# A change to a kernel

A Trainium2 kernel in raw Bass for eight cores. Each change is traced through the code before it is run; then its result is given, and at the end why.

## The inputs

From the reference program:

~~~python
kernel_name = 'mk_conv_seq_d2_conv_nchw192_9d1003'
~~~

The reference program's inputs, by name, type and shape, before any split over the cores:

~~~text
x: float32 [4, 192, 128, 128]
L0_conv_g1: float32 [192]
L0_conv_b1: float32 [192]
L0_conv_w_qkv: float32 [576, 192, 1, 1]
L0_conv_w_dw: float32 [576, 1, 3, 3]
L0_conv_temp: float32 [6, 1, 1]
L0_conv_w_head: float32 [6, 6, 3, 3]
L0_conv_w_proj: float32 [192, 192, 1, 1]
L0_conv_g2: float32 [192]
L0_conv_b2: float32 [192]
L0_conv_w_fc1: float32 [384, 192]
L0_conv_b_fc1: float32 [384]
L0_conv_w_fc2: float32 [192, 384]
L0_conv_b_fc2: float32 [192]
L0_conv_w_sa: float32 [1, 192, 3, 3]
L0_conv_b_sa: float32 [1]
L1_conv_ln_w: float32 [192]
L1_conv_ln_b: float32 [192]
L1_conv_in_proj_w: float32 [384, 192]
L1_conv_conv_w: float32 [192, 1, 3, 3]
L1_conv_conv_b: float32 [192]
L1_conv_x_proj_w: float32 [4, 20, 192]
L1_conv_dt_proj_w: float32 [4, 192, 12]
L1_conv_dt_proj_b: float32 [4, 192]
L1_conv_A_log: float32 [4, 192, 4]
L1_conv_Ds: float32 [4, 192]
L1_conv_out_norm_w: float32 [192]
L1_conv_out_norm_b: float32 [192]
L1_conv_out_proj_w: float32 [192, 192]
~~~

## The kernel

This version passes the check below. Parts that the changes do not touch are left out, as marked.

~~~python
import concourse.bass as bass
from concourse import mybir
from contextlib import ExitStack
import numpy as np
FP32 = mybir.dt.float32
BF16 = mybir.dt.bfloat16
FP32R = mybir.dt.float32r
ALU = mybir.AluOpType
ACT = mybir.ActivationFunctionType
AXX = mybir.AxisListType.X
B, C, HH, WW = 1, 192, 128, 128
CORES, IMAGES = 8, 4
L = HH * WW
P = 96
ROWS = 4
NPX = ROWS * WW
CHUNKS = HH // ROWS
# ... lines 18 to 23 left out
class Chunk:
    def __init__(self, b, j, i):
# ... lines 26 to 36 left out
        self.is_convolved = self.is_real or self.is_last
    def back(self, k):
        return Chunk(self.b, self.j, self.i - k)
# ... lines 40 to 52 left out
def attention_statistics(nc, d):
    with ExitStack() as ctx:
        def sb(name, shape, dt=FP32):
            return ctx.enter_context(nc.sbuf_tensor("a_" + name, shape, dt))
# ... lines 57 to 61 left out
        def sem(name):
            sems.append(nc.alloc_semaphore("a_" + name))
            return sems[-1]
# ... lines 65 to 67 left out
        ident = sb("ident", [P, P])
        ln_gb = sb("ln_gb", [P, 2, 2])
# ... lines 70 to 85 left out
        raw = [sb(f"raw{p}", [P, 4, ROWS + 2, WW + 2]) for p in range(2)]
        v_raw = [sb(f"v_raw{p}", [P, 2, NPX]) for p in range(2)]
        zeros = sb("zeros", [P, WW])
        prod = [sb(f"prod{i}", [P, ROWS, WW]) for i in range(PRODS)]
        qc = [sb(f"qc{p}", [P, 2, ROWS, WW]) for p in range(2)]
        kc = [sb(f"kc{p}", [P, 2, ROWS, WW]) for p in range(2)]
        k_squares = sb("k_squares", [P, ROWS, WW])
        k_sums = sb("k_sums", [P, 2, CHUNKS + 1])
        k_sum = sb("k_sum", [P, 2])
        qkt = sb("qkt", [128, ROWS, 2, 2, P])
# ... lines 96 to 111 left out
        acc_ps = [ps(f"acc_ps{h}", [P, ROWS, WW]) for h in range(3)]
# ... lines 113 to 143 left out
        raw_ready = sem("raw_ready")
        conv_seq = sem("conv_seq")
# ... lines 146 to 156 left out
        VTAPS, PTAPS, PSUMS, TURNS = 27, 9, 8, 4
        loads = [(ident, d["ident"][0:P, 0:P]), (wdw, d["wdw"]), (ln_gb, d["ln1_gb"]), (wqkv, d["wqkv"])]
# ... lines 159 to 165 left out
        def _(sp):
# ... lines 167 to 173 left out
            def store_v(k):
                sp.wait_ge(qkv_evac, k.q * 6 + 6)
                px = bass.ds((k.s * ROWS + 1) * WW, NPX)
# ... lines 177 to 201 left out
            for dst, src in loads:
# ... lines 203 to 217 left out
        def _(pool):
# ... lines 219 to 225 left out
            for p in range(2):
                nc.gpsimd.memset(raw[p][:, :, :, 0:1], 0.0)
                last = nc.gpsimd.memset(raw[p][:, :, :, WW + 1:WW + 2], 0.0)
# ... lines 229 to 240 left out
            def start(b):
                pool.wait_ge(zero_row_ready, 1)
                pool.wait_ge(img_done, b)
                clear(raw[0][:, :, 0:2, 1:WW + 1])
# ... lines 245 to 254 left out
            def step(k):
                if isinstance(k.j, int) and k.s == CHUNKS + 2:
                    pool.wait_ge(conv_seq, k.back(3).c * VTAPS)
                    pool.wait_ge(prod_ready, k.back(3).c * PTAPS)
                    clear(raw[0][:, :, 2:3, 1:WW + 1])
# ... lines 260 to 263 left out
                if k.back(3).is_convolved:
# ... lines 265 to 268 left out
        def _(dve):
            dve.wait_ge(bias_ready, 1)
            nc.vector.tensor_copy(qkv_bias[:], acc_ps[0][:, 0, 0:6]).then_inc(bias_taken, 1)
            def conv(k, lo, hi):
                if lo == 0:
                    dve.wait_ge(raw_ready, k.c + 1)
# ... lines 275 to 278 left out
                for t in range(lo, hi):
                    dy, dx = TAPS[t]
                    for n, (src, out) in enumerate(tiles):
                        window = raw[k.p][:, src, dy:dy + ROWS, dx:dx + WW]
                        w = wdw[:, src, t:t + 1]
                        if k.c or t:
                            dve.wait_ge(conv_seq, k.c * VTAPS + 3 * (t - 1) + n + 1)
                        if t == 0:
                            ins = nc.vector.tensor_scalar(acc_ps[n][:], window, w, None, ALU.mult)
                        else:
                            ins = nc.vector.scalar_tensor_tensor(out if t == 8 else acc_ps[n][:], window, w,
                                                                 acc_ps[n][:], ALU.mult, ALU.add)
                        ins.then_inc(conv_seq, 1)
# ... lines 292 to 296 left out
            def normalize(k):
# ... lines 298 to 302 left out
                for h in range(2):
                    last = nc.vector.scalar_tensor_tensor(x1[k.p][:, h], xc[k.p][:, h], ln_gb[:, h, 0:1], stat_ps[:],
                                                          ALU.mult, ALU.mult)
                last.then_inc(x1_ready, 1)
            def step(k):
# ... lines 308 to 310 left out
                if older.is_convolved:
# ... lines 312 to 314 left out
                if older.is_convolved:
                    conv(older, 6, 9)
            def prepare_head():
                dve.wait_ge(end_loaded, DMA * len(end_loads))
                for dx in range(3):
                    nc.vector.tensor_tensor(head_w[:, :, 3 * dx:3 * dx + 3, :], head_w[:, :, 3 * dx:3 * dx + 3, :],
                                            head_mask[:], ALU.mult).then_inc(v_prep, 1)
# ... lines 322 to 329 left out
            def end(b):
# ... lines 331 to 340 left out
                eye = ident[:].unsqueeze(1).broadcast_to([P, 2, P])
                after(link(nc.vector.reduce_sum(k_sum[:], k_sums[:], axis=AXX)))
                for h in range(2):
                    last = nc.vector.tensor_scalar(dk[:, h], ident[0:P, :], k_sum[:, h:h + 1], None, ALU.mult)
                link(last)
                dq_done = link(nc.vector.tensor_tensor(dq[:], gram_ps[:, :, 0:P], eye, ALU.mult))
# ... lines 347 to 364 left out
                for h in range(2):
                    last = nc.vector.tensor_scalar(gs[:, h], gs[:, h], nqs[:, h:h + 1], temp[:, h:h + 1],
                                                   ALU.mult, ALU.mult)
                k = link(last)
                after(k)
                k = link(nc.vector.tensor_tensor(s_pad[:, :, 1:HD + 1], gs[:], nks[:], ALU.mult))
# ... lines 371 to 373 left out
                link(nc.vector.tensor_scalar(mx[:], mx[:], -1.0, None, ALU.mult))
# ... lines 375 to 377 left out
                for h in range(2):
                    for j in range(3):
                        r = slice(32 * j, 32 * j + 32)
                        last = nc.vector.tensor_scalar(attn_bd[r, h, r], ex[r, h], sm[r, h:h + 1], None, ALU.mult)
# ... lines 382 to 388 left out
        def _(act):
            act.wait_ge(w_ready, 1)
            act.wait_ge(w_loaded, DMA * len(loads))
# ... lines 392 to 401 left out
            def rows_above(k):
# ... lines 403 to 405 left out
                act.wait_ge(conv_seq, k.back(1).c * VTAPS)
                act.wait_ge(prod_ready, k.back(1).c * PTAPS)
                act.wait_ge(raw_ready, k.c)
                nc.scalar.copy(raw[k.p][:, :, 0:2, 1:WW + 1],
                               raw[1 - k.p][:, :, ROWS:ROWS + 2, 1:WW + 1]).then_inc(carried, 1)
                if k.is_last:
                    act.wait_ge(zeros_ready, k.b * 2 + 2)
                    act.wait_ge(carried, (k.b + 1) * CHUNKS)
                    act.sem_inc(raw_ready, 1)
            def take_qkv(k, t):
                act.wait_ge(qkv_ready, k.q * 6 + t + 1)
                if t < 4:
                    nc.scalar.activation(raw[k.p][:, t, 2:ROWS + 2, 1:WW + 1],
# ... lines 419 to 424 left out
                if t == 3:
                    act.wait_ge(qkv_evac, k.q * 6 + 4)
                    act.wait_ge(carried, k.c)
                    act.sem_inc(raw_ready, 1)
# ... lines 429 to 433 left out
            def product(k, t):
                if t == 0:
                    act.wait_ge(raw_ready, k.c + 1)
# ... lines 437 to 440 left out
                nc.scalar.activation(prod[(k.c * PTAPS + t) % PRODS][:], raw[k.p][:, 1, dy:dy + ROWS, dx:dx + WW], ACT.Identity,
                                     scale=wdw[:, 1, t:t + 1], bias=consts[:, 1:2]).then_inc(prod_ready, 1)
            def square_k(k):
                act.wait_ge(conv_seq, (k.c + 1) * VTAPS)
                rows = slice(1 if k.is_first else 0, 1 if k.is_last else ROWS)
# ... lines 446 to 453 left out
            def step(k):
                newer, older, oldest = k.back(2), k.back(3), k.back(4)
                def products(lo, hi):
                    for n in range(lo, hi):
                        if older.is_convolved:
# ... lines 459 to 462 left out
                def turned_rows(i, of_k):
                    if oldest.is_convolved:
# ... lines 465 to 468 left out
                if newer.is_convolved:
# ... lines 470 to 488 left out
                if oldest.is_convolved:
# ... lines 490 to 504 left out
        def _(pe):
            pe.wait_ge(w_ready, 1)
            pe.wait_ge(w_loaded, DMA * len(loads))
            for t in range(6):
                for h in range(2):
                    last = nc.tensor.matmul(acc_ps[0][:, 0, t:t + 1], wqkv[:, h, t * P:(t + 1) * P], ln_gb[:, h, 1:2],
                                            start=(h == 0), stop=(h == 1))
            last.then_inc(bias_ready, 1)
            def turn(k, i, of_k):
                if of_k or i:
                    pe.wait_ge(conv_seq, (k.c + 1) * VTAPS)
                else:
                    pe.wait_ge(add_seq, (k.c + 1) * PSUMS)
                    pe.wait_ge(conv_seq, (k.c + 1) * VTAPS)
                pe.wait_ge(turn_evac, k.c * TURNS + 2 * i + of_k)
                source = kc if of_k else qc
                for r in range(2):
                    for h in range(2):
                        last = nc.tensor.transpose(turn_ps[:, r, h], source[k.p][:, h, 2 * i + r], ident[:])
                last.then_inc(turned, 1)
            def gram(k):
                pe.wait_ge(turn_evac, (k.c + 1) * TURNS)
                rows = range(1 if k.is_first else 0, 1 if k.is_last else ROWS)
# ... lines 528 to 548 left out
            def step(k):
# ... lines 550 to 554 left out
                def turn_rows(i, of_k):
                    if oldest.is_convolved:
# ... lines 557 to 567 left out
                if oldest.is_convolved:
# ... lines 569 to 589 left out
def attention_and_mlp(nc, d):
    with ExitStack() as ctx:
        def sb(name, shape, dt=FP32):
            return ctx.enter_context(nc.sbuf_tensor("b_" + name, shape, dt))
# ... lines 594 to 598 left out
        def sem(name):
            sems.append(nc.alloc_semaphore("b_" + name))
            return sems[-1]
        VTAPS, IN_DMAS = 18, 3
        mean_w = sb("mean_w", [P, P])
        ln_gb = sb("ln_gb", [P, 2, 2])
# ... lines 605 to 617 left out
        raw = [sb(f"raw{p}", [P, 2, ROWS + 2, WW + 2]) for p in range(2)]
        v = [sb(f"v{p}", [P, 2, ROWS, WW]) for p in range(2)]
# ... lines 620 to 635 left out
        acc_ps = [ps(f"acc_ps{h}", [P, ROWS, WW]) for h in range(2)]
# ... lines 637 to 648 left out
        conv_seq = sem("conv_seq")
# ... lines 650 to 673 left out
        loads = [(ln_gb, d["ln2_gb"]), (ln1_gb, d["ln1_gb"]), (w1, d["w1"]), (b1, d["b1"]), (w2, d["w2"]), (b2, d["b2"]), (wsa, d["wsa"]), (wdw, d["wdw"])]
# ... lines 675 to 685 left out
            def back(self, k):
                return Turn(self.j, self.i - k, self.b)
# ... lines 688 to 702 left out
        def _(sp):
            def load(b, s, p, waits=True):
# ... lines 705 to 708 left out
                rows = bass.ds(s * NPX, (ROWS + 2) * WW)
                for h in range(2):
                    sp.dma_start(raw[p][:, h, :, 1:WW + 1],
# ... lines 712 to 718 left out
            def store_taps(b, s, p):
                sp.wait_ge(taps_copied, b * CHUNKS + s + 1)
                sp.dma_start(planes[b, :, bass.ds(s * ROWS + 1, ROWS), 1:WW + 1],
# ... lines 722 to 750 left out
            for dst, src in loads:
# ... lines 752 to 766 left out
        def _(pool):
# ... lines 768 to 770 left out
            for p in range(2):
                nc.gpsimd.memset(raw[p][:, :, :, 0:1], 0.0)
                nc.gpsimd.memset(raw[p][:, :, :, WW + 1:WW + 2], 0.0)
# ... lines 774 to 808 left out
        def _(dve):
            dve.wait_ge(w_loaded, DMA * len(loads))
# ... lines 811 to 813 left out
            for h in range(2):
                last = nc.vector.tensor_scalar(w1[:, h], w1[:, h], ln_gb[:, h, 0:1], None, ALU.mult)
# ... lines 816 to 838 left out
            def normalize(k):
# ... lines 840 to 844 left out
                nc.vector.tensor_tensor(xg[k.p][:], xn[k.p][:], r, ALU.mult).then_inc(xg_done, 1)
            def conv(k, lo, hi):
                if not k.is_real:
                    return
                for t in range(lo, hi):
                    dy, dx = TAPS[t]
                    for h in range(2):
                        window = raw[k.p][:, h, dy:dy + ROWS, dx:dx + WW]
                        w = wdw[:, 4 + h, t:t + 1]
                        if k.q or t:
                            dve.wait_ge(conv_seq, k.q * VTAPS + 2 * (t - 1) + h + 1)
                        if t == 0:
                            dve.wait_ge(xv_loaded[k.p], (k.pairs + 1) * IN_DMAS * DMA)
                            ins = nc.vector.tensor_scalar(acc_ps[h][:], window, w, None, ALU.mult)
                        else:
                            if t == 8 and k.q >= 2:
                                dve.wait_ge(o_ready, k.q - 1)
                            ins = nc.vector.scalar_tensor_tensor(v[k.p][:, h] if t == 8 else acc_ps[h][:], window, w,
                                                                 acc_ps[h][:], ALU.mult, ALU.add)
                        ins.then_inc(conv_seq, 1)
# ... lines 865 to 884 left out
        def _(act):
            act.wait_ge(w_ready, 1)
            act.wait_ge(w_loaded, DMA * len(loads))
# ... lines 888 to 937 left out
        def _(pe):
            pe.wait_ge(w_ready, 1)
            pe.wait_ge(w_loaded, DMA * len(loads))
            for t in range(3):
                for h in range(2):
                    last = nc.tensor.matmul(mlp_ps[0][:, t:t + 1], w1[:, h, 128 * t:128 * t + 128], ln_gb[:, h, 1:2],
# ... lines 944 to 964 left out
            def attend(k):
                pe.wait_ge(mt_loaded, (k.b + 1) * DMA)
                pe.wait_ge(conv_seq, (k.q + 1) * VTAPS)
# ... lines 968 to 1010 left out
DIRS, RANK, STATES = 4, 12, 4
NDT, NBC = DIRS * RANK, DIRS * 2 * STATES
def gate_and_scan_inputs(nc, d):
    with ExitStack() as ctx:
        def sb(name, shape, dt=FP32):
            return ctx.enter_context(nc.sbuf_tensor("c_" + name, shape, dt))
        def ps(name, shape):
            return ctx.enter_context(nc.psum_tensor("c_" + name, shape, FP32))
        sems = []
        ctx.callback(nc.all_engine_barrier)
        ctx.callback(nc.clear_and_free_semaphores, sems)
        def sem(name):
            sems.append(nc.alloc_semaphore("c_" + name))
            return sems[-1]
        mean_w = sb("mean_w", [P, P])
        ones = sb("ones", [P, P])
        ln_gb = sb("ln_gb", [P, 2, 2])
        w_in = sb("w_in", [P, 2, 2 * C])
        cw = sb("cw", [P, 2, 9])
        cb = sb("cb", [P, 2])
        w_x = sb("w_x", [P, 2, NDT + NBC])
        b_sa = sb("b_sa", [P, 1])
        consts = sb("consts", [P, 2])
        b_half = sb("b_half", [P, 1])
        bias_in = sb("bias_in", [P, 4])
        x2 = [sb(f"x2{p}", [P, 2, NPX]) for p in range(2)]
        y = [sb(f"y{p}", [P, 2, NPX]) for p in range(2)]
        taps = [sb(f"taps{p}", [P, NPX]) for p in range(2)]
        gate = sb("gate", [P, NPX])
        x4 = [sb(f"x4{p}", [P, 2, NPX]) for p in range(2)]
        xn = [sb(f"xn{p}", [P, 2, NPX]) for p in range(2)]
        xg = [sb(f"xg{p}", [P, 2, NPX]) for p in range(2)]
        x4_sum = sb("x4_sum", [P, NPX])
        sq = sb("sq", [P, 2, NPX])
        sq_sum = sb("sq_sum", [P, NPX])
        prod = [sb(f"prod{p}", [P, 2, ROWS, WW]) for p in range(2)]
# ... lines 1047 to 1052 stand in the diff
        xd = [sb(f"xd{p}", [NDT + NBC, NPX]) for p in range(2)]
        u_back = [sb(f"u_back{p}", [P, ROWS, WW]) for p in range(2)]
        gate_ps = ps("gate_ps", [P, NPX])
        mean_ps = ps("mean_ps", [P, NPX])
        stat_ps = ps("stat_ps", [P, NPX])
        xz_ps = [ps(f"xz_ps{t}", [P, NPX]) for t in range(2)]
        acc_ps = [ps(f"acc_ps{h}", [P, ROWS, WW]) for h in range(2)]
        xd_ps = ps("xd_ps", [P, NPX])
        w_loaded = sem("w_loaded")
        w_ready = sem("w_ready")
        in_loaded = [sem(f"in_loaded{p}") for p in range(2)]
        x4_stored = [sem(f"x4_stored{p}") for p in range(2)]
        z_stored = [sem(f"z_stored{p}") for p in range(2)]
        u_stored = [sem(f"u_stored{p}") for p in range(2)]
        bias_ready = sem("bias_ready")
        w_folded = sem("w_folded")
        x4_summed = sem("x4_summed")
        sq_summed = sem("sq_summed")
        prod_ready = sem("prod_ready")
        tail_added = sem("tail_added")
        gate_sum = sem("gate_sum")
        tanh_ready = sem("tanh_ready")
        gate_ready = sem("gate_ready")
        gated = sem("gated")
        x4_ready = sem("x4_ready")
        mu_ready = sem("mu_ready")
        xc_ready = sem("xc_ready")
        sq_ready = sem("sq_ready")
        var_ready = sem("var_ready")
        ln_done = sem("ln_done")
        r_ready = sem("r_ready")
        xg_ready = sem("xg_ready")
        xz_ready = sem("xz_ready")
        x_evac = sem("x_evac")
        z_ready = sem("z_ready")
        zero_row_ready = sem("zero_row_ready")
        zeros_ready = sem("zeros_ready")
        carried = sem("carried")
        raw_ready = sem("raw_ready")
        conv_seq = sem("conv_seq")
        u_ready = sem("u_ready")
        u_turned = sem("u_turned")
        xd_ready = sem("xd_ready")
# ... lines 1096 to 1102 stand in the diff
        def projected(q):
            return 4 * min(q, OWN) + 2 * max(q - OWN, 0)
        block = ctx.enter_context(nc.Block())
        @block.sync
        def _(sp):
            for dst, src in loads:
                sp.dma_start(dst[:], src).then_inc(w_loaded, DMA)
            def load(k, waits=True):
                b, s, p = k.b, k.s, k.p
                if waits:
                    sp.wait_ge(x4_ready, k.q - 1)
                    sp.wait_ge(gate_sum, k.q - 1)
                px = bass.ds(s * NPX, NPX)
                for dy in range(3):
                    view = d["planes"][b, 3 * dy * PLANE:3 * dy * PLANE + 3 * (PLANE + 1)].rearrange("(t n) -> t n", t=3)
                    rows = view[:, bass.ds((s * ROWS + dy) * (WW + 2), ROWS * (WW + 2))]
                    rows = rows.rearrange("t (r c) -> t r c", c=WW + 2)[:, :, 0:WW]
                    sp.dma_start(taps[p][3 * dy:3 * dy + 3, :].rearrange("t (r w) -> t r w", w=WW),
                                 rows).then_inc(in_loaded[p], DMA)
                sp.dma_start(y[p][:], yv[b, :, :, px]).then_inc(in_loaded[p], DMA)
                sp.dma_start(x2[p][:], x2v[b, :, :, px]).then_inc(in_loaded[p], DMA)
            def store_x4(k):
                sp.wait_ge(x4_ready, k.q + 1)
                sp.dma_start(x4v[k.b, :, :, bass.ds(k.s * NPX, NPX)], x4[k.p][:]).then_inc(x4_stored[k.p], DMA)
            def store_z(k):
                sp.wait_ge(z_ready, k.q * 2 + 2)
                sp.dma_start(zv[k.b, :, :, bass.ds(k.s * NPX, NPX)], sz[k.p][:]).then_inc(z_stored[k.p], DMA)
            def store_u(k):
                lo, hi = 1 if k.is_first else 0, 1 if k.is_last else ROWS
                b, p = k.b, k.p
                sp.wait_ge(u_ready, k.c + 1)
                px = bass.ds(k.s * NPX + (lo - 1) * WW, (hi - lo) * WW)
                own = slice(lo * WW, hi * WW)
                sp.dma_start(uv[b, :, :, px], u[p][:, :, lo:hi, :].rearrange("p h r w -> p h (r w)")).then_inc(u_stored[p], DMA)
                sp.wait_ge(u_turned, k.c + 1)
                last = L - (k.s * NPX + (lo - 1) * WW)
                sp.dma_start(d["u_reversed"][:, last - (hi - lo) * WW:last],
                             u_back[p][LANES - P:P, ROWS - hi:ROWS - lo, :].rearrange("c r w -> c (r w)")).then_inc(u_stored[p], DMA)
                sp.wait_ge(xd_evac, k.c + 1)
                sp.dma_start(d["dts"][:, b, :, px], xd[p][0:NDT, own]).then_inc(u_stored[p], DMA)
                sp.dma_start(d["bc"][:, b, :, px], xd[p][NDT:NDT + NBC, own]).then_inc(u_stored[p], DMA)
            def step(k, following=None):
                if k.is_real:
                    if k.s < OWN:
# ... lines 1147 to 1149 left out
                if 0 <= k.back(2).s < OWN:
                    store_z(k.back(2))
                if k.back(5).is_convolved:
                    store_u(k.back(5))
            def image(b, more):
                for i in range(6):
                    step(Chunk(b, 0, i), Chunk(b, 0, i + 2))
                for j in range(3, CHUNKS // 2 - 1):
                    step(Chunk(b, j, 0), Chunk(b, j, 2))
                    step(Chunk(b, j, 1), Chunk(b, j, 3))
                for i in range(2):
                    step(Chunk(b, 0, CHUNKS - 2 + i), Chunk(b + 1, 0, i) if more else None)
                for i in range(LATE + 1):
                    step(Chunk(b, 0, CHUNKS + i))
            sp.wait_ge(w_ready, 1)
            for i in range(2):
                load(Chunk(0, 0, i), waits=False)
            image(0, False)
            for p in range(2):
                sp.wait_ge(x4_stored[p], DMA * OWN // 2)
                sp.wait_ge(z_stored[p], DMA * OWN // 2)
                sp.wait_ge(u_stored[p], DMA * U_DMAS * B * (CHUNKS // 2 + 1 - p))
        @block.gpsimd
        def _(pool):
            nc.gpsimd.memset(mean_w[:], 1.0 / C)
            nc.gpsimd.memset(ones[:], 1.0)
            for p in range(2):
                nc.gpsimd.memset(taps[p][:], 0.0)
            nc.gpsimd.memset(consts[:, 0:1], LN_EPS)
            nc.gpsimd.memset(consts[:, 1:2], 0.0)
            nc.gpsimd.memset(zeros[:], 0.0).then_inc(zero_row_ready, 1)
            for p in range(2):
                nc.gpsimd.memset(raw[p][:, :, :, 0:1], 0.0)
                last = nc.gpsimd.memset(raw[p][:, :, :, WW + 1:WW + 2], 0.0)
            last.then_inc(w_ready, 1)
            def clear(rows):
                z = zeros[:, None, None, :].to_broadcast(rows.shape)
                nc.gpsimd.tensor_tensor(rows, z, z, ALU.add).then_inc(zeros_ready, 1)
            def add_last_tap(k):
                pool.wait_ge(prod_ready, k.c + 1)
                pool.wait_ge(conv_seq, k.c * VTAPS + VTAPS)
                nc.gpsimd.tensor_tensor(acc[k.p][:], acc[k.p][:], prod[k.p][:], ALU.add).then_inc(tail_added, 1)
            def turn_u(k):
                pool.wait_ge(u_ready, k.c + 1)
                pool.wait_ge(u_stored[k.p], k.c_pairs * U_DMAS * DMA)
                nc.gpsimd.tensor_copy(u_back[k.p][:].rearrange("c r w -> c (r w)")[:, ::-1],
                                      u[k.p][:, 1].rearrange("c r w -> c (r w)")).then_inc(u_turned, 1)
            def sum_squares(k):
                pool.wait_ge(sq_ready, k.q + 1)
                pool.wait_ge(var_ready, k.q)
                nc.gpsimd.tensor_tensor(sq_sum[:], sq[:, 0], sq[:, 1], ALU.add).then_inc(sq_summed, 1)
            def times_gate(k):
                pool.wait_ge(gate_ready, k.q + 1)
                pool.wait_ge(in_loaded[k.p], (k.pairs + 1) * IN_DMAS * DMA)
                g = gate[:].unsqueeze(1).broadcast_to([P, 2, NPX])
                nc.gpsimd.tensor_tensor(y[k.p][:], y[k.p][:], g, ALU.mult).then_inc(gated, 1)
            def add_gated(k):
                pool.wait_ge(x4_stored[k.p], min(k.pairs, OWN // 2) * DMA)
                if k.q >= 2:
                    pool.wait_ge(xc_ready, k.q - 1)
                pool.wait_ge(gated, k.q + 1)
                nc.gpsimd.tensor_tensor(x4[k.p][:], x2[k.p][:], y[k.p][:], ALU.add).then_inc(x4_ready, 1)
                pool.wait_ge(x4_ready, k.q + 1)
                pool.wait_ge(mu_ready, k.q)
                nc.gpsimd.tensor_tensor(x4_sum[:], x4[k.p][:, 0], x4[k.p][:, 1], ALU.add).then_inc(x4_summed, 1)
            def step(k):
                if k.is_first:
                    pool.wait_ge(zero_row_ready, 1)
                    pool.wait_ge(conv_seq, k.c * VTAPS)
                    pool.wait_ge(prod_ready, k.c)
                    clear(raw[0][:, :, 0:2, 1:WW + 1])
                if isinstance(k.j, int) and k.s == CHUNKS + 2:
                    pool.wait_ge(conv_seq, k.back(3).c * VTAPS)
                    pool.wait_ge(prod_ready, k.back(3).c)
                    clear(raw[0][:, :, 2:3, 1:WW + 1])
                if k.back(4).is_convolved:
                    add_last_tap(k.back(4))
                if k.is_real:
                    times_gate(k)
                if k.back(1).is_real:
                    sum_squares(k.back(1))
                if k.is_real:
                    add_gated(k)
                if k.back(5).is_convolved:
                    turn_u(k.back(5))
            image_loop(pool, step, LATE + 1)
        @block.vector
        def _(dve):
            dve.wait_ge(w_loaded, DMA * len(loads))
            dve.wait_ge(w_ready, 1)
            dve.wait_ge(bias_ready, 1)
# ... lines 1241 to 1246 stand in the diff
                for i in range(lo, hi):
# ... lines 1248 to 1253 stand in the diff
                        dve.wait_ge(conv_seq, k.c * VTAPS + i - 1)
                    if t == 0:
                        ins = nc.vector.tensor_scalar(acc_ps[h][:], window, w, None, ALU.mult)
                    elif t < 7:
                        ins = nc.vector.scalar_tensor_tensor(acc_ps[h][:], window, w, acc_ps[h][:], ALU.mult, ALU.add)
                    else:
                        if h == 0 and k.c >= 2:
                            dve.wait_ge(u_ready, k.c - 1)
                        ins = nc.vector.scalar_tensor_tensor(acc[k.p][:, h], window, w, acc_ps[h][:], ALU.mult, ALU.add)
                    ins.then_inc(conv_seq, 1)
            def center(k):
                dve.wait_ge(mu_ready, k.q + 1)
                dve.wait_ge(x4_ready, k.q + 1)
                dve.wait_ge(xg_ready, k.q)
                mu = mean_ps[:].unsqueeze(1).broadcast_to([P, 2, NPX])
                nc.vector.tensor_tensor(xn[k.p][:], x4[k.p][:], mu, ALU.subtract).then_inc(xc_ready, 1)
            def normalize(k):
                dve.wait_ge(r_ready, k.q + 1)
                dve.wait_ge(xc_ready, k.q + 1)
                if k.q >= 2:
                    dve.wait_ge(xz_ready, projected(k.q - 1))
                r = stat_ps[:].unsqueeze(1).broadcast_to([P, 2, NPX])
                nc.vector.tensor_tensor(xg[k.p][:], xn[k.p][:], r, ALU.mult).then_inc(xg_ready, 1)
            def gate_of(k):
                dve.wait_ge(tanh_ready, k.q + 1)
                dve.wait_ge(gated, k.q)
                nc.vector.tensor_scalar(gate[:], gate_ps[:], 0.5, 0.5, ALU.mult, ALU.add).then_inc(gate_ready, 1)
            def step(k):
                now, older = k.back(1), k.back(3)
                if now.is_real:
                    center(now)
                if k.is_real:
                    gate_of(k)
                if older.is_convolved:
                    conv(older, 0, 13)
                if now.is_real:
                    normalize(now)
                if older.is_convolved:
                    conv(older, 13, 16)
            image_loop(dve, step, LATE - 1)
        @block.scalar
        def _(act):
            act.wait_ge(w_ready, 1)
            act.wait_ge(w_loaded, DMA * len(loads))
            act.wait_ge(w_folded, 1)
            def square(k):
                act.wait_ge(xc_ready, k.q + 1)
                act.wait_ge(sq_summed, k.q)
                nc.scalar.activation(sq[:], xn[k.p][:], ACT.Square).then_inc(sq_ready, 1)
            def tanh_of(k):
                act.wait_ge(gate_sum, k.q + 1)
                nc.scalar.activation(gate_ps[:], gate_ps[:], ACT.Tanh, scale=0.5, bias=b_half[:]).then_inc(tanh_ready, 1)
            def deviation(k):
                nc.scalar.preload_act_table_set("natural_log_exp_and_others")
                act.wait_ge(var_ready, k.q + 1)
                nc.scalar.activation(log_var[:], stat_ps[:], ACT.Ln, bias=consts[:, 0:1]).then_inc(ln_done, 1)
                act.wait_ge(ln_done, k.q + 1)
                nc.scalar.activation(stat_ps[:], log_var[:], ACT.Exp, scale=-0.5, bias=consts[:, 1:2]).then_inc(r_ready, 1)
            def rows_above(k):
                if k.is_first:
                    act.wait_ge(zeros_ready, k.b * 2 + 1)
                    return
                act.wait_ge(conv_seq, k.back(1).c * VTAPS)
                act.wait_ge(prod_ready, k.back(1).c)
                act.wait_ge(raw_ready, k.c)
                nc.scalar.copy(raw[k.p][:, :, 0:2, 1:WW + 1],
                               raw[1 - k.p][:, :, ROWS:ROWS + 2, 1:WW + 1]).then_inc(carried, 1)
                if k.is_last:
                    act.wait_ge(zeros_ready, k.b * 2 + 2)
                    act.wait_ge(carried, (k.b + 1) * CHUNKS)
                    act.sem_inc(raw_ready, 1)
            def take_x(k):
                for t in range(2):
                    act.wait_ge(xz_ready, projected(k.q) + t + 1)
                    nc.scalar.activation(raw[k.p][:, t, 2:ROWS + 2, 1:WW + 1],
                                         xz_ps[t][:].rearrange("p (r w) -> p r w", w=WW), ACT.Identity,
                                         bias=bias_in[:, t:t + 1]).then_inc(x_evac, 1)
                act.wait_ge(x_evac, k.q * 2 + 2)
                act.sem_inc(raw_ready, 1)
            def last_tap(k):
                act.wait_ge(raw_ready, k.c + 1)
                act.wait_ge(tail_added, k.c if k.is_first else k.c - 1)
                dy, dx = TAPS[8]
                for h in range(2):
                    last = nc.scalar.activation(prod[k.p][:, h], raw[k.p][:, h, dy:dy + ROWS, dx:dx + WW], ACT.Identity,
                                                scale=cw[:, h, 8:9], bias=consts[:, 1:2])
                last.then_inc(prod_ready, 1)
            def silu_u(k):
                act.wait_ge(tail_added, k.c + 1)
                act.wait_ge(u_stored[k.p], k.c_pairs * U_DMAS * DMA)
                for h in range(2):
                    last = nc.scalar.activation(u[k.p][:, h], acc[k.p][:, h], ACT.Silu, bias=cb[:, h:h + 1])
                last.then_inc(u_ready, 1)
            def silu_z(k):
                act.wait_ge(z_stored[k.p], k.pairs * DMA)
                for t in range(2):
                    act.wait_ge(xz_ready, projected(k.q) + t + 3)
                    nc.scalar.activation(sz[k.p][:, t], xz_ps[t][:], ACT.Silu,
                                         bias=bias_in[:, 2 + t:3 + t]).then_inc(z_ready, 1)
            def take_xd(k):
                act.wait_ge(xd_ready, k.c + 1)
                act.wait_ge(u_stored[k.p], k.c_pairs * U_DMAS * DMA)
                nc.scalar.copy(xd[k.p][:], xd_ps[0:NDT + NBC, :]).then_inc(xd_evac, 1)
            def step(k):
                if k.is_first:
                    nc.scalar.preload_act_table_set("silu_and_others")
                    tanh_of(k)
                if k.back(1).is_real:
                    square(k.back(1))
                if k.back(2).is_convolved:
                    rows_above(k.back(2))
                if k.back(3).is_convolved:
                    last_tap(k.back(3))
                if k.back(2).is_real:
                    take_x(k.back(2))
                if k.back(1).is_real:
                    deviation(k.back(1))
                nc.scalar.preload_act_table_set("silu_and_others")
                if k.back(-1).is_real:
                    tanh_of(k.back(-1))
                if k.back(4).is_convolved:
                    silu_u(k.back(4))
                if 0 <= k.back(2).s < OWN:
                    silu_z(k.back(2))
                if k.back(4).is_convolved:
                    take_xd(k.back(4))
            image_loop(act, step, LATE, out=2)
        @block.tensor
        def _(pe):
            pe.wait_ge(w_ready, 1)
            pe.wait_ge(w_loaded, DMA * len(loads))
            for t in range(4):
                for h in range(2):
                    last = nc.tensor.matmul(xd_ps[0:P, t:t + 1], w_in[:, h, P * t:P * t + P], ln_gb[:, h, 1:2],
# ... lines 1388 to 1393 stand in the diff
                    if t < 2:
                        pe.wait_ge(z_ready, 2 * min(k.q, OWN) - 1 + t) if k.q else None
                        pe.wait_ge(x_evac, k.q * 2 - 1 + t) if k.q else None
                    else:
                        pe.wait_ge(x_evac, k.q * 2 + t - 1)
                    for h in range(2):
                        last = nc.tensor.matmul(xz_ps[t % 2][:], w_in[:, h, P * t:P * t + P], xg[k.p][:, h],
                                                start=(h == 0), stop=(h == 1))
                    last.then_inc(xz_ready, 1)
            def sum_taps(k):
                pe.wait_ge(in_loaded[k.p], (k.pairs + 1) * IN_DMAS * DMA)
                pe.wait_ge(gate_ready, k.q)
                nc.tensor.matmul(gate_ps[:], ones[:], taps[k.p][:], start=True, stop=True).then_inc(gate_sum, 1)
            def mean(k):
                pe.wait_ge(x4_summed, k.q + 1)
                pe.wait_ge(xc_ready, k.q)
                nc.tensor.matmul(mean_ps[:], mean_w[:], x4_sum[:], start=True, stop=True).then_inc(mu_ready, 1)
            def variance(k):
                pe.wait_ge(sq_summed, k.q + 1)
                pe.wait_ge(xg_ready, k.q)
                nc.tensor.matmul(stat_ps[:], mean_w[:], sq_sum[:], start=True, stop=True).then_inc(var_ready, 1)
            def x_proj(k):
                pe.wait_ge(u_ready, k.c + 1)
                pe.wait_ge(xd_evac, k.c)
                for h in range(2):
                    last = nc.tensor.matmul(xd_ps[0:NDT + NBC, :], w_x[:, h], u[k.p][:, h].rearrange("p r w -> p (r w)"),
                                            start=(h == 0), stop=(h == 1))
                last.then_inc(xd_ready, 1)
# ... lines 1422 to 1427 stand in the diff
                    variance(k.back(1))
                if k.back(-1).is_real:
                    sum_taps(k.back(-1))
                if 0 <= k.back(2).s < OWN:
                    project(k.back(2), (2, 3))
                if k.is_real:
                    mean(k)
                if k.back(4).is_convolved:
                    x_proj(k.back(4))
            image_loop(pe, step, LATE, out=2)
SPLIT = 1024
SEGMENTS = 4
ORDER_ROWS = 2 * 2 * STATES
def split_and_turn(nc, d):
    with ExitStack() as ctx:
        def sb(name, shape, dt=FP32):
            return ctx.enter_context(nc.sbuf_tensor("t_" + name, shape, dt))
        sems = []
        ctx.callback(nc.all_engine_barrier)
        ctx.callback(nc.clear_and_free_semaphores, sems)
        def sem(name):
            sems.append(nc.alloc_semaphore("t_" + name))
            return sems[-1]
        STRETCH = L // SEGMENTS
        STEPS = STRETCH // SPLIT
        BY_COL = SEGMENTS * ORDER_ROWS
        STRIP = WW // SEGMENTS
        STEP_COLS = SPLIT // HH
        rows = sb("rows", [2 * BY_COL, STRETCH])
        flat = sb("flat", [2 * BY_COL, STRETCH])
        rest = sb("rest", [2 * BY_COL, STRETCH])
        parts = sb("parts", [2 * BY_COL, 3, STRETCH], BF16)
        dts = sb("dts", [SEGMENTS * 2 * RANK, STRETCH])
        turned_dts = sb("turned_dts", [SEGMENTS * 2 * RANK, STRETCH])
        rows_loaded = sem("rows_loaded")
# ... lines 1463 to 1543 left out
LANES = 128
# ... lines 1545 to 1551 left out
class Unit:
# ... lines 1553 to 1577 left out
    def of_y(self, x):
# ... lines 1579 to 1581 left out
        return x[:].rearrange("p (w h) -> p h w", h=OUT_H)[:, k * ROWS:(k + 1) * ROWS, :]
# ... lines 1583 to 1610 left out
def selective_scans(nc, d):
    with ExitStack() as ctx:
        def sb(name, shape, dt=FP32):
            return ctx.enter_context(nc.sbuf_tensor("d_" + name, shape, dt))
# ... lines 1615 to 1619 left out
        def sem(name):
            sems.append(nc.alloc_semaphore("d_" + name))
            return sems[-1]
# ... lines 1623 to 1631 left out
        ident = sb("ident", [LANES, LANES])
# ... lines 1633 to 1668 left out
        raw_ready = sem("raw_ready")
# ... lines 1670 to 1702 left out
        def final(n):
            rows = slice(n * ROWS, (n + 1) * ROWS)
# ... lines 1705 to 1713 left out
        def _(sp):
            sp.dma_start(ident[:], d["ident"]).then_inc(ident_loaded, DMA)
# ... lines 1716 to 1749 left out
            for x in ALL:
                if x.n == TILE_START:
                    sp.wait_ge(raw_ready, TILE_START)
# ... lines 1753 to 1759 left out
                if not x.columns and x.row + ROW_DEPTH < len(row_units):
                    sp.wait_ge(b_ready, (x.n + 1) * STATES)
                    sp.wait_ge(raw_ready, x.n + 1)
# ... lines 1763 to 1774 left out
        def _(pool):
# ... lines 1776 to 1785 left out
            def times_u(x):
# ... lines 1787 to 1790 left out
                nc.gpsimd.tensor_tensor(x.shaped(du[x.p][:]), x.shaped(dt[x.p][:]), x.of_u(u),
                                        ALU.mult).then_inc(du_ready, 1)
            def times_c(x, q):
# ... lines 1794 to 1798 left out
                for i, (lanes, first_row) in enumerate(x.halves):
# ... lines 1800 to 1807 left out
                    nc.gpsimd.tensor_tensor(c, states, c, ALU.mult).then_inc(hc_ready, 1)
# ... lines 1809 to 1834 left out
        def _(dve):
# ... lines 1836 to 1843 left out
            def times_b(x, q):
# ... lines 1845 to 1847 left out
                nc.vector.tensor_tensor(b_ps[:, n], b_ps[:, n], du[x.p][:].unsqueeze(1).broadcast_to([LANES, 2, UNIT]),
                                        ALU.mult).then_inc(dbu_ready, 1)
            def scan(x, n):
# ... lines 1851 to 1859 left out
                nc.vector.tensor_tensor_scan(x.run(h[x.p][:, n]), x.run(da[x.p][:, n]), x.run(b_ps[:, n]), initial,
                                             ALU.mult, ALU.add).then_inc(scanned, 1)
            def begin_y(x):
                if x.o == 0 and x.has_y:
# ... lines 1864 to 1866 left out
                    nc.vector.scalar_tensor_tensor(x.of_y(y)[on], x.as_y(x.of_u(u))[on], skip_sum[on],
                                                   x.as_y(y_ps[:])[on], ALU.mult, ALU.add).then_inc(y_begun, 1)
# ... lines 1869 to 1875 left out
            def start(t):
# ... lines 1877 to 1881 left out
                nc.vector.tensor_scalar(a[:], a[:], RATE_MAX, -1.0, ALU.min, ALU.mult).then_inc(a_ready, 1)
# ... lines 1883 to 1911 left out
        def _(act):
            act.wait_ge(const_ready, 1)
            nc.scalar.preload_act_table_set("natural_log_exp_and_others")
            def e_of(x):
                act.wait_ge(raw_ready, x.n + 1)
# ... lines 1917 to 1980 left out
        def _(pe):
# ... lines 1982 to 1990 left out
            def raw_dt(x):
# ... lines 1992 to 2001 left out
                last.then_inc(raw_ready, 1)
# ... lines 2003 to 2023 left out
            def spread_c(x, q):
# ... lines 2025 to 2030 left out
                for n in range(2):
                    for i, source in enumerate(x.sources):
                        if x.columns:
                            last = spread(out[:, n], x, source, STATES + 2 * q + n, x.halves[i][1])
                        elif not x.both or source[0] == x.y_lanes:
                            last = spread(out[:, n], x, source, STATES + 2 * q + n)
                last.then_inc(c_ready, 1)
            def sum_y(x, q):
# ... lines 2039 to 2041 left out
                if q == 0:
                    pe.wait_ge(y_begun, x.begun)
                    pe.wait_ge(y_added, x.added)
                    if x.o and x.columns:
                        nc.tensor.matmul(out, ident[:], x.of_y(y), start=True, stop=False)
                pe.wait_ge(hc_ready, x.products + (q + 1) * len(x.halves))
                for n in range(2):
                    state = 2 * q + n
                    last = nc.tensor.matmul(out, ident[:], hc_of(x)[:, state],
                                            start=(state == 0 and not (x.o and x.columns)), stop=(state == STATES - 1))
                last.then_inc(y_summed, 1)
            def sum_final(n):
# ... lines 2054 to 2059 left out
                for i, way in enumerate(final(n)):
                    last = nc.tensor.matmul(out, ident[:, BOTH_WAYS * i:BOTH_WAYS * (i + 1)], way, start=(i == 0), stop=(i == 1))
# ... lines 2062 to 2089 left out
def output_projection(nc, d, stored):
    with ExitStack() as ctx:
        def sb(name, shape, dt=FP32):
            return ctx.enter_context(nc.sbuf_tensor("e_" + name, shape, dt))
# ... lines 2094 to 2098 left out
        def sem(name):
            sems.append(nc.alloc_semaphore("e_" + name))
            return sems[-1]
        mean_w = sb("mean_w", [P, P])
        ln_gb = sb("ln_gb", [P, 2, 2])
# ... lines 2104 to 2134 left out
        CHUNKS = HH // ROWS // 2
        TOTAL = B * CHUNKS
        loads = [(ln_gb, d["ln4_gb"]), (w_out, d["w_out"])]
# ... lines 2138 to 2146 left out
            def back(self, k):
                return Chunk(self.j, self.i - k)
# ... lines 2149 to 2158 left out
        def _(sp):
            for dst, src in loads:
# ... lines 2161 to 2172 left out
            def turn(b, j, i, more):
                store(b, j * DEEP + i, i)
                for load, ahead in ((load_zx, DEEP), (load_y, 2 * DEEP - 1)):
# ... lines 2176 to 2178 left out
                    elif more:
# ... lines 2180 to 2215 left out
        def _(dve):
            dve.wait_ge(w_loaded, DMA * len(loads))
# ... lines 2218 to 2223 left out
            def scale(k):
                dve.wait_ge(r_ready, k.q + 1)
                dve.wait_ge(yc_ready, k.q + 1)
                for h in range(2):
                    last = nc.vector.scalar_tensor_tensor(yn[k.p][:, h], yn[k.p][:, h], ln_gb[:, h, 0:1],
                                                          rstd[:, 1, :], ALU.mult, ALU.mult)
# ... lines 2230 to 2235 left out
            def times_z(k):
# ... lines 2237 to 2240 left out
                for h in range(2):
                    last = nc.vector.scalar_tensor_tensor(yz[k.p][:, h], yn[k.p][:, h], ln_gb[:, h, 1:2],
                                                          sz[k.p][:, h], ALU.add, ALU.mult)
# ... lines 2244 to 2275 left out
        def _(pe):
            pe.wait_ge(w_ready, 1)
            pe.wait_ge(w_loaded, DMA * len(loads))
# ... lines 2279 to 2306 left out
def layout(inputs):
    a = {k: np.asarray(v) for k, v in inputs.items()}
    C, P = 192, 96
# ... lines 2310 to 2313 left out
    out["ident"] = np.eye(128, dtype=np.float32)
# ... lines 2315 to 2330 left out
    out["ln3_gb"] = halves(np.stack([a["L1_conv_ln_w"], a["L1_conv_ln_b"]], -1))
    out["w_in"] = halves(a["L1_conv_in_proj_w"].T)
    out["cw"] = np.ascontiguousarray(a["L1_conv_conv_w"].reshape(2, P, 9).swapaxes(0, 1))
    out["cb"] = np.ascontiguousarray(a["L1_conv_conv_b"].reshape(2, P).T)
    out["b_sa"] = np.repeat(a["L0_conv_b_sa"].reshape(1, 1), P, 0)
    xp = a["L1_conv_x_proj_w"]
    xp = np.concatenate([xp[:, :12].reshape(48, C), xp[:, 12:].reshape(32, C)], 0)
    out["w_x"] = halves(xp.T)
# ... lines 2339 to 2421 left out
~~~

## The check

Each version is built for the chip and then run in the instruction-level simulator with its race detector on. The run must end, and the outputs must be finite and agree with the reference within bounds. A version can fail by a data race, a semaphore race, a deadlock, NaN or inf, wrong values, a read of memory that it has not written, or a refusal by the build. The simulator fills memory that was never written with NaN and refuses most reads of bytes that still belong to an earlier tile.

## Change 1, to the kernel above

~~~diff
--- before.py
+++ after.py
@@ -1047,6 +1047,8 @@
         log_var = sb("log_var", [P, NPX])
         raw = [sb(f"raw{p}", [P, 2, ROWS + 2, WW + 2]) for p in range(2)]
         zeros = sb("zeros", [P, WW])
+        ident = sb("ident", [P, P])
+        first_tap = sb("first_tap", [P, 2, P])
         acc = [sb(f"acc{p}", [P, 2, ROWS, WW]) for p in range(2)]
         sz = [sb(f"sz{p}", [P, 2, NPX]) for p in range(2)]
         u = [sb(f"u{p}", [P, 2, ROWS, WW]) for p in range(2)]
@@ -1096,7 +1098,7 @@
         xd_evac = sem("xd_evac")
         IN_DMAS, U_DMAS = 5, 4
         VTAPS = 16
-        loads = [(ln_gb, d["ln3_gb"]), (w_in, d["w_in"]), (cw, d["cw"]), (cb, d["cb"]), (w_x, d["w_x"]), (b_sa, d["b_sa"])]
+        loads = [(ident, d["ident"][0:P, 0:P]), (ln_gb, d["ln3_gb"]), (w_in, d["w_in"]), (cw, d["cw"]), (cb, d["cb"]), (w_x, d["w_x"]), (b_sa, d["b_sa"])]
         x2v, yv, x4v, zv, uv = (d[k].rearrange("b (h p) n -> b p h n", h=2) for k in ("x2", "y", "x4", "sz", "u"))
         LATE = 5
         OWN = CHUNKS // 2
@@ -1241,6 +1243,7 @@
             nc.vector.tensor_copy(bias_in[:], xd_ps[0:P, 0:4])
             nc.vector.tensor_scalar(b_half[:], b_sa[:], 0.5, None, ALU.mult)
             for h in range(2):
+                nc.vector.tensor_scalar(first_tap[:, h], ident[:], cw[:, h, 0:1], None, ALU.mult)
                 last = nc.vector.tensor_scalar(w_in[:, h], w_in[:, h], ln_gb[:, h, 0:1], None, ALU.mult)
             last.then_inc(w_folded, 1)
             def conv(k, lo, hi):
@@ -1248,6 +1251,8 @@
                     (dy, dx), h, t = TAPS[i // 2], i % 2, i // 2
                     window = raw[k.p][:, h, dy:dy + ROWS, dx:dx + WW]
                     w = cw[:, h, t:t + 1]
+                    if t == 0 and k.s >= OWN:
+                        continue
                     if i == 0:
                         dve.wait_ge(raw_ready, k.c + 1)
                     if k.c or t:
@@ -1388,6 +1393,12 @@
                                             start=(h == 0), stop=(h == 1))
             last.then_inc(bias_ready, 1)
             pe.wait_ge(w_folded, 1)
+            def start_conv(k):
+                pe.wait_ge(raw_ready, k.c + 1)
+                pe.wait_ge(conv_seq, k.c * VTAPS)
+                for h in range(2):
+                    nc.tensor.matmul(acc_ps[h][:], first_tap[:, h], raw[k.p][:, h, 0:ROWS, 0:WW],
+                                     start=True, stop=True).then_inc(conv_seq, 1)
             def project(k, outs):
                 pe.wait_ge(xg_ready, k.q + 1)
                 for t in outs:
@@ -1422,6 +1433,8 @@
             def step(k):
                 if k.is_first:
                     sum_taps(k)
+                if k.back(3).is_convolved and k.back(3).s >= OWN:
+                    start_conv(k.back(3))
                 if k.back(2).is_real:
                     project(k.back(2), (0, 1))
                 if k.back(1).is_real:
~~~

### Trace

1. The diff, hunk by hunk.
 - Hunk 1 adds SBUF tensors `ident` [96, 96] and `first_tap` [96, 2, 96] to the third stage: 384 + 768 = 1152 bytes per partition.
 - Hunk 2 adds a load of `d["ident"][0:P, 0:P]` to `loads`, counted on `w_loaded`.
 - Hunk 3 makes DVE write `first_tap[:, h]` = ident times `cw[:, h, 0:1]` before each fold of `w_in`.
 - Hunk 4 makes DVE's `conv` skip i = 0 and i = 1 when `k.s >= OWN` (16). The `raw_ready` wait under `if i == 0` is skipped too.
 - Hunk 5 adds PE's `start_conv`. It waits on `raw_ready` and `conv_seq`, then issues two matmuls into `acc_ps[0]` and `acc_ps[1]`, each adding 1 to `conv_seq`.
 - Hunk 6 calls it at the top of PE's step for `k.back(3)`.

2. Space and load counts. The large tiles are five pairs of 8192 bytes (x2, y, x4, xn, xg), four more pairs of 8192, 12480 for `raw`, and about 30 KB of others, roughly 115 KB in all. An extra 1152 bytes is harmless. Every visible wait on `w_loaded` uses `DMA * len(loads)`, which grows with the list. The source `out["ident"]` is a 128×128 `np.eye`, so the corner [0:96, 0:96] is in bounds.

3. Is `first_tap` written before PE reads it? DVE waits for `w_loaded` in full before it reads `ident` and `cw`. It issues first_tap h0, w_in h0, first_tap h1, w_in h1, and `last.then_inc(w_folded, 1)` sits on the last of these. The VectorE queue is strict FIFO, and the next op does not start until the pipe is empty, so the earlier writes are behind that increment. PE has `pe.wait_ge(w_folded, 1)` before `start_conv` can run. This closes.

4. Operand legality. The stationary operand is [96, 96] fp32 and the moving operand is [96, 4, 128] fp32, giving 512 output columns at 96 partitions. That is exactly one 2 KiB bank. The PSUM tensors number 3 + 2 + 2 + 1 = 8 banks, so `acc_ps[0]` and `acc_ps[1]` are separate banks. With `start=True`, each matmul overwrites its bank. Mathematically diag(w)ᵀ @ raw equals w·raw, which is the old `tensor_scalar` for tap 0 if `TAPS[0]` is (0, 0). `TAPS` is left out; nothing printed contradicts it.

5. Who writes the bytes PE reads in `raw[k.p][:, k_h, 0:4, 0:128]`? Column 0 is zeroed by Pool before `w_ready`, which PE awaits. Rows 0:2 come from `rows_above` and the rest from `take_x`; ACT then increments `raw_ready` after waiting on `x_evac`. `pe.wait_ge(raw_ready, k.c + 1)` covers them. For the last chunk, `rows_above` waits on `zeros_ready` and `carried` before its `raw_ready` increment. DVE has lost its own `raw_ready` wait, but its i = 2 waits on a `conv_seq` value that PE reaches only after that wait. This also closes.

6. Deadlock? At PE step 19, `back(3)` is chunk 16. PE needs `raw_ready` ≥ 17, given by ACT's step 18 in `take_x(16)`, which needs project(16, (0, 1)) at PE step 18. It also needs `conv_seq` ≥ 256, which is DVE's conv of chunk 15 at DVE step 18. That step contains normalize(17), needing `var_ready` 18, from PE's variance(17) at PE step 18. gate_of(18) needs gate_sum of 18, issued at PE step 17. All of these precede PE step 19 in PE order. For the last chunk, 32, the call is at step 35: its `raw_ready` comes from ACT step 34. No cycle appears in the printed lines.

7. Reuse of `raw` and `acc_ps`. ACT's `rows_above` for chunk c waits on `conv_seq` ≥ (c−1)·16, which requires all 16 increments of chunk c−2, PE's two among them. `acc_ps` of chunk c−1 is finished at `conv_seq` ≥ c·16, which PE awaits. So the boundary between chunks holds, provided the values inside a chunk mean what they say.

8. Inside a chunk, do they? Take chunk 16, base 256. Before the change all sixteen increments came from one in-order engine, so 258 could only mean i = 0 and i = 1 had finished. Now:
 - PE issues matmul h0 (+1) and matmul h1 (+1), with no wait between.
 - DVE i = 2 (t = 1, h = 0) runs `dve.wait_ge(conv_seq, k.c * VTAPS + i - 1)`, that is ≥ 257. Only matmul h0 can bring this about, since h1 completes after h0 and DVE's increments lie behind the wait. This one is sound.
 - DVE i = 2 then updates `acc_ps[0]` and adds 1. Matmul h1 may still be running on `acc_ps[1]`.
 - DVE i = 3 (t = 1, h = 1) waits for ≥ 258. Two different increments can take the count from 257 to 258: PE's matmul h1, or DVE's own i = 2.

9. Does anything order these two? PE's h1 has no wait on DVE, and DVE i = 2 has no wait on h1. The second `conv_seq` threshold is the only guard for `acc_ps[1]`. If i = 2 finishes first, the count reads 258 while h1 is in flight, and i = 3 reads and writes `acc_ps[1]` in the bank PE is writing. The PSUM page of the Trainium skill calls such an overlap a collision. That would be a data race as a consequence, but the root is the ambiguous wait.

10. Could DVE program order rescue it? It orders i = 2 before i = 3, which only makes the wrong increment more readily available. Could i = 4's wait for 259 help? It comes after i = 3. Timing does not order anything either: an fp32 `scalar_tensor_tensor` of 512 elements is under a microsecond, and the fp32 matmul duration is not stated by the Trainium skill, so no margin can be claimed.

11. Is that place reached? `k.s >= OWN` holds for chunks 16 to 32, so it recurs in every chunk of the second half. Chunks 0 to 15 keep the old single-engine counting. Other waiters (ACT, Pool) use multiples of 16, whose total requires all increments of a chunk, so they remain unambiguous.

12. Weighing. Space, operands, initialisation, deadlock and inter-chunk reuse close. What remains is the `conv_seq` ≥ 258 wait in chunk 16, which can be met either by PE's second matmul or by DVE's own i = 2. The two increments are unordered on every schedule, whether or not the accesses really overlap. The possible clash on `acc_ps[1]` follows only if the timing falls that way. The forecast is a semaphore race on `conv_seq`, with the bank clash as the runner-up.

Verdict before the run: it fails with a semaphore race (chance of passing: 7 in 100).

### Result

The version failed with a semaphore race.

~~~text
SemaphoreRace: DVE (I-15428) waits for semaphore $139 c_conv_seq >= 258, which can be met by PE (I-17700) (incremented it to 258) and also by DVE (I-15426) (incremented it to 259): on hardware the wait may pass after either.
~~~

## Why change 1 failed

Another version passed the same check. Against the failing version (the hunks that bear on the fault; 3 others are left out):

~~~diff
--- before.py
+++ after.py
@@ -1092,16 +1092,18 @@
         carried = sem("carried")
         raw_ready = sem("raw_ready")
         conv_seq = sem("conv_seq")
+        conv_begun = sem("conv_begun")
         u_ready = sem("u_ready")
         u_turned = sem("u_turned")
         xd_ready = sem("xd_ready")
         xd_evac = sem("xd_evac")
         IN_DMAS, U_DMAS = 5, 4
-        VTAPS = 16
         loads = [(ident, d["ident"][0:P, 0:P]), (ln_gb, d["ln3_gb"]), (w_in, d["w_in"]), (cw, d["cw"]), (cb, d["cb"]), (w_x, d["w_x"]), (b_sa, d["b_sa"])]
         x2v, yv, x4v, zv, uv = (d[k].rearrange("b (h p) n -> b p h n", h=2) for k in ("x2", "y", "x4", "sz", "u"))
         LATE = 5
         OWN = CHUNKS // 2
+        def convolved(c):
+            return 16 * min(c, OWN) + 14 * max(c - OWN, 0)
         def projected(q):
             return 4 * min(q, OWN) + 2 * max(q - OWN, 0)
         block = ctx.enter_context(nc.Block())
@@ -1255,8 +1257,10 @@
                         continue
                     if i == 0:
                         dve.wait_ge(raw_ready, k.c + 1)
-                    if k.c or t:
-                        dve.wait_ge(conv_seq, k.c * VTAPS + i - 1)
+                    if t == 1 and k.s >= OWN:
+                        dve.wait_ge(conv_begun, 2 * (k.c - OWN) + h + 1)
+                    elif k.c or t:
+                        dve.wait_ge(conv_seq, convolved(k.c) - (2 if k.s >= OWN else 0) + i - 1)
                     if t == 0:
                         ins = nc.vector.tensor_scalar(acc_ps[h][:], window, w, None, ALU.mult)
                     elif t < 7:
@@ -1395,10 +1399,10 @@
             pe.wait_ge(w_folded, 1)
             def start_conv(k):
                 pe.wait_ge(raw_ready, k.c + 1)
-                pe.wait_ge(conv_seq, k.c * VTAPS)
+                pe.wait_ge(conv_seq, convolved(k.c))
                 for h in range(2):
                     nc.tensor.matmul(acc_ps[h][:], first_tap[:, h], raw[k.p][:, h, 0:ROWS, 0:WW],
-                                     start=True, stop=True).then_inc(conv_seq, 1)
+                                     start=True, stop=True).then_inc(conv_begun, 1)
             def project(k, outs):
                 pe.wait_ge(xg_ready, k.q + 1)
                 for t in outs:
~~~

In the failing version, two engines count on `conv_seq`. Chunk 16 starts from 16·16 = 256. `start_conv` issues two matmuls, h = 0 and h = 1, each with `.then_inc(conv_seq, 1)`. DVE skips i = 0 and 1, so i = 2 waits `k.c * VTAPS + i - 1` = 257. Only matmul h0 can supply that. Then i = 2 adds its own count while matmul h1 may be unfinished. The i = 3 wait for 258 can therefore be met by PE or by DVE's i = 2, as the message says. In the simulated order PE made 258 and DVE 259.

The deciding rule is that, where every increment adds 1 as here, an increment which a wait did not count must be ordered after the wait or after the increments that the wait counted. In the original kernel every `conv_seq` increment came from DVE.

The repair gives PE `conv_begun`. DVE's t = 1 taps wait `2 * (k.c - OWN) + h + 1`, which is 1 and 2 in chunk 16. `conv_seq` returns to DVE alone and gains 14 per late chunk, counted by `convolved`; i = 4 waits 256 - 2 + 3 = 257, met by i = 2. This is a cure: i = 3 now truly waits for matmul h1.

On a chip (not run), an early pass would let DVE touch `acc_ps[1]` during the PE write. The PSUM page makes that a collision with wrong data, if the timing falls so.

The trace in hindsight. The forecast was right, and step 8 decided it: 257 to 258 by matmul h1 or by DVE's i = 2, exactly the pair reported.

Step 3 closes on a false ground: "the next op does not start until the pipe is empty, so the earlier writes are behind that increment". The VectorE page calls this drain a start-to-start gap, not a data-visibility fence. Its conclusion is accepted by the simulator, since the passing version keeps those lines.

These counts recompute correctly: 1152 bytes, 8 banks, 256, 257 and 258.

Step 4 rested on the left-out `TAPS`. The pass settles that doubt and step 6's deadlock question for the simulator. The bank clash of steps 9 and 12 is absent from the passing version, where i = 3 waits on `conv_begun`.

To carry over. When part of a chain counted on one semaphore moves to another engine, list for each intermediate threshold every increment that could bring the count there; where two unordered engines can, totals at chunk boundaries may still be sound while the waits inside are not.
